# A change to a kernel

A Trainium2 kernel in raw Bass. Each change is traced through the code before it is run; then its result is given, and at the end why.

## The kernel

This version passes the check below. Parts that the changes do not touch are left out, as marked.

~~~python
from collections import namedtuple
from contextlib import ExitStack
import concourse.bass as bass
from concourse import mybir
P = 128
PER = 8
GE = P * PER
UNROLL = 4
COPIES = 4
HALF = PER // 2
WIN = 64
EPS = 1e-5
SLOPE = 0.2
UNIT = 4
# ... lines 15 to 33 left out
RING = 8
BITS = 3
BATCH = 4
# ... lines 37 to 60 left out
def known(s):
    return isinstance(s, int)
def at_least(s, n):
    return (not known(s)) or s >= n
def count(s, u, unit, ahead=0):
    g, v = s + ahead, (u + ahead) % UNROLL
    if known(s):
        return unit * (g // UNROLL + 1)
    return (g - v) * (unit // UNROLL) + unit
def gnn_layer(nc, x, src, dst, edge, Wn, bn, Wq, bq, Wk, bk, Wv, bv, We, be, A1, b1, A2, b2,
# ... lines 71 to 80 left out
    NT = -(-N // P)
    WIDE = N - (P - 1) * NT
    NPAD = NT * P
    NBK = NT + 1
# ... lines 85 to 89 left out
    NU = NT * PASSES
# ... lines 91 to 107 left out
    with ExitStack() as ctx:
        def sb(name, shape, dt=F32):
            return ctx.enter_context(nc.sbuf_tensor(name, shape, dt))
        def sem(name):
            return ctx.enter_context(nc.semaphore(name))
        passed = sem("passed")
        eps = sb("eps", [P, 1])
        ident = sb("ident", [P, P])
        ident_b = sb("ident_b", [P, P], BF16)
# ... lines 117 to 145 left out
        with ExitStack() as st:
            def tmp(name, shape, dt=F32):
                return st.enter_context(nc.sbuf_tensor(name, shape, dt))
            def psum(name, shape):
                return st.enter_context(nc.psum_tensor(name, shape, F32))
# ... lines 151 to 223 left out
            with nc.Block() as block:
                @block.gpsimd
                def _(pool):
                    nc.gpsimd.memset(dgroup[:, CH - 1, :], 0).then_inc(made, 1)
                    nc.gpsimd.memset(eps[:], EPS).then_inc(made, 1)
                    nc.gpsimd.memset(ident[:], 0.0).then_inc(made, 1)
# ... lines 230 to 252 left out
                    nc.gpsimd.affine_select(out=edge_of, in_=edge_of, compare_op=ALU.is_ge, fill=0.0,
                                            base=0, pattern=[[-H, BATCH], [-COLS, UNIT]], channel_multiplier=1).then_inc(made, 1)
                    pool.wait_ge(made, N_FILLED + 6)
                    nc.gpsimd.affine_select(out=edge_of, in_=edge_of, compare_op=ALU.is_ge, fill=0.0,
                                            base=H - 1, pattern=[[H, BATCH], [COLS, UNIT]], channel_multiplier=-1).then_inc(made, 1)
# ... lines 258 to 260 left out
                    for h in range(2):
                        nc.gpsimd.iota(start_i[:, h, :], [[CAPS[h], NBK]], base=0, channel_multiplier=0).then_inc(made, 1)
# ... lines 263 to 281 left out
                def _(sp):
# ... lines 283 to 334 left out
                    sp.wait_ge(b2_in, 16 * UNIT * BATCH)
# ... lines 336 to 338 left out
                def _(pe):
# ... lines 340 to 343 left out
                    pe.transpose(ps_w[:, 0, 2 * P:2 * P + DE], we[:], ident[0:DE, 0:DE]).then_inc(w_turned, 1)
# ... lines 345 to 349 left out
                    pe.matmul(ps_w[:, 0, 0:P], bcol[:, 0:1].to_broadcast([P, P]), a1[:, 0, :], start=True, stop=True)
                    pe.matmul(ps_w[:, 0, P:2 * P], bcol[:, 1:2].to_broadcast([P, P]), a1[:, 1, :], start=True, stop=False)
                    pe.matmul(ps_w[:, 0, P:2 * P], bcol[:, 2:3].to_broadcast([P, P]), a1[:, 2, :], start=False,
                              stop=True).then_inc(w_made, 1)
                    def turn(s, u):
                        pe.wait_ge(xn_ready, s + 1)
                        if at_least(s, 2):
                            pe.wait_ge(hT_ready, s - 1)
                        for k in range(tiles(s)):
                            last = pe.transpose(ps_t[:, u % 2, k * P:(k + 1) * P], xn[:, u % 2, k, :], ident[:])
                        last.then_inc(turned, 1)
                    def project(s, u):
                        pe.wait_ge(hT_ready, s + 1)
                        if known(s) and s == 0:
# ... lines 364 to 371 left out
                    def step(s, u):
                        if upto_last(s + 1):
                            turn(s + 1, u + 1)
# ... lines 375 to 378 left out
                    for c in range(CH):
                        pe.matmul(ps_w[:, 0, c * P:(c + 1) * P], dmin[:, c:c + 1].to_broadcast([P, P]), ident[:],
                                  start=True, stop=True)
                        last = pe.matmul(ps_w[:, 1, c * P:(c + 1) * P], dspan[:, c:c + 1].to_broadcast([P, P]), ident[:],
# ... lines 383 to 385 left out
                def _(act):
# ... lines 387 to 407 left out
                    def copy_last(s, u):
# ... lines 409 to 411 left out
                        nc.scalar.activation(raw[:, u % 2, :], ps_m[:, NB - 1, :], ACT.Copy).then_inc(raw_ready, 1)
# ... lines 413 to 423 left out
                def _(dve):
                    def stats_of(s, u):
                        dve.wait_ge(x_in[u], count(s, u, 32) + (16 if u == 0 else 0))
# ... lines 427 to 458 left out
                    def constants():
# ... lines 460 to 466 left out
                        nc.vector.tensor_copy(ident_b[:], ident[:]).then_inc(ready, 1)
                        nc.vector.tensor_copy(before_b[:], tri_f[:]).then_inc(ready, 1)
                    def weights_of():
# ... lines 470 to 480 left out
                        for m in range(BATCH):
# ... lines 482 to 491 left out
                    def step(s, u):
                        if known(s) and LOOP_END < s <= LOOP_END + 2 * CH:
# ... lines 494 to 496 left out
                        if known(s) and s == -1:
# ... lines 498 to 500 left out
                        if known(s) and s == -2:
# ... lines 502 to 516 left out
        def group_edges(s):
            return TAIL0 if known(s) and s == LAST else s * GE
        def in_group(s, n):
            return (not known(s)) or 0 <= s + n < NG
# ... lines 521 to 523 left out
        def looped(eng, lo, hi, step):
            assert lo % UNROLL == 0 and (hi - lo) % UNROLL == 0
            with eng.Fori(0, (hi - lo) // UNROLL) as i:
# ... lines 527 to 529 left out
        def group_steps(eng, step):
            one_by_one(0, UNROLL, step)
            looped(eng, UNROLL, LOOPS_END, step)
            one_by_one(LOOPS_END, NG, step)
        INSIDE = DONE * NT
        def has_unit(o, i, k):
            return (not known(i)) or 0 <= i * o.units + k < o.u_total
        def past_unit(o, i, k):
            return (not known(i)) or i * o.units + k >= 0
# ... lines 539 to 542 left out
        def units_left(o, i):
            return o.units if not known(i) else min(o.units, o.u_total - i * o.units)
        def batch_size(o, i, k):
            return min(BATCH, units_left(o, i) - k // BATCH * BATCH)
        def ended(o, i, k):
            if not past_unit(o, i, k):
                return None
            i, k = unit_of(o, i, k)
            return (i, k) if k % BATCH == batch_size(o, i, k) - 1 else None
# ... lines 552 to 554 left out
        def spread_count(o, i, k):
            g = i * o.units + k
            if o.inside:
                return g + 1
# ... lines 559 to 577 stand in the diff
                sp.sem_inc(passed, 1)
            h, row = place_of(p, b)
            sp.dma_start(o.u_rows[:, r, :, :],
                         slots_tab[h][bass.ds(row, UNIT * P), :].rearrange("(c p) f -> p c f", p=P)[:, :, D:D + U0]).then_inc(o.u_in[r], 16)
            sp.dma_start(o.q_bits[:, r, :], qb_tab[bass.ds(b * P, P), :]).then_inc(o.u_in[r], 16)
        def spread_lo(pe, o, i, k):
            g, n, r = i * o.units + k, o.ps_lo.shape[1], o.lo_b.shape[1]
            pe.wait_ge(o.lo_ready, g + 1)
            if past_unit(o, i, k - n):
# ... lines 587 to 594 stand in the diff
            r, one = o.u_rows.shape[1], o.onehot.shape[1]
            pe.wait_ge(o.u_in[k % r], in_count(o, i, k))
            if past_unit(o, i, k - n):
                pe.wait_ge(o.mid_ready, g - (n - 1))
            for c in range(UNIT):
                pe.matmul(o.ps_z[:, k % n, c, :], o.u_rows[:, k % r, c, 1:U0], ident[:], is_transpose=True,
                          start=(c == 0), stop=False, skip_group_check=True)
            pe.wait_ge(o.one_ready, g + 1)
            for m in range(BITS):
# ... lines 604 to 611 stand in the diff
            pe.wait_ge(o.mid_ready, g + 1)
            if m == 0 and past_unit(o, i, k - 1):
                pe.wait_ge(o.raised_ready, batch_at(o, i, k))
            if k == 1 and o.ps_sum is o.ps_s and past_unit(o, i, -o.units):
                pe.wait_ge(o.scored, i)
# ... lines 617 to 624 stand in the diff
            at, w = first * UNIT, batch_size(o, i, k) * UNIT
            own = o.ps_sum is not o.ps_s
            pe.wait_ge(o.kept_ready, batch_at(o, i, k) + 1)
# ... lines 628 to 635 stand in the diff
            act.wait_ge(o.s_ready, heads_count(o, i, k))
            if past_unit(o, i, first - 1):
                act.wait_ge(o.kept_ready, batch_at(o, i, k))
            nc.scalar.activation(o.raised[:], o.ps_s[:, 0:P], ACT.Identity, bias=b2_at[:, 0:1]).then_inc(o.raised_ready, 1)
        def keep_heads(dve, o, i, k):
            first = k // BATCH * BATCH
            dve.wait_ge(o.raised_ready, batch_at(o, i, k) + 1)
            if past_unit(o, i, first - 1):
                dve.wait_ge(o.sum_made, sum_count(o, i, first - 1))
            nc.vector.scalar_tensor_tensor(o.kept[:], o.raised[:], SLOPE, o.raised[:], ALU.mult, ALU.max).then_inc(o.kept_ready, 1)
        def take_scores(dve, o, i):
            w = units_left(o, i) * UNIT
            at = bass.ds(i * (o.units * UNIT) + o.first * UNIT, w)
            dve.wait_ge(o.sum_made, sum_count(o, i, units_left(o, i) - 1))
            if o.inside:
                nc.vector.tensor_copy(score[:, at], o.ps_sum[:, P:P + w]).then_inc(o.scored, 1)
            else:
                dve.wait_ge(mask_chain, 2)
                nc.vector.tensor_tensor(score[:, at], o.ps_sum[:, P:P + w], weight[:, at], ALU.add).then_inc(o.scored, 1)
        def scale_z(act, o, i, k):
            g, n = i * o.units + k, o.low.shape[1]
            act.wait_ge(o.z_ready, z_count(o, i, k))
            if past_unit(o, i, k - n):
                act.wait_ge(o.mid_ready, g - (n - 1))
            nc.scalar.activation(o.low[:, k % n, :, :], o.ps_z[:, k % o.ps_z.shape[1], :, :], ACT.Copy, scale=SLOPE
                                 ).then_inc(o.low_ready, 1)
        def local_ids(dve, o, i, k):
            r, n = o.u_rows.shape[1], o.lo_b.shape[1]
            dve.wait_ge(o.u_in[k % r], in_count(o, i, k))
            if past_unit(o, i, k - n):
                dve.wait_ge(o.lo_spread, spread_count(o, i, k - n))
            nc.vector.tensor_copy(o.lo_b[:, k % n, :], o.u_rows[:, k % r, :, 0]).then_inc(o.lo_ready, 1)
        def one_of(dve, o, i, k):
            n = o.onehot.shape[1]
            dve.wait_ge(o.lo_spread, spread_count(o, i, k))
            if past_unit(o, i, k - n):
                dve.wait_ge(o.z_ready, z_count(o, i, k - n))
            nc.vector.tensor_scalar(o.onehot[:, k % n, :, :], o.ps_lo[:, k % o.ps_lo.shape[1], :, :], part[:, 0:1], None, ALU.is_equal
                                    ).then_inc(o.one_ready, 1)
        def leaky_z(dve, o, i, k):
            g, n = i * o.units + k, o.mid.shape[1]
            dve.wait_ge(o.low_ready, g + 1)
            if past_unit(o, i, k - n):
                dve.wait_ge(o.s_ready, heads_count(o, i, k - n))
            nc.vector.tensor_tensor(o.mid[:, k % n, :, :], o.low[:, k % o.low.shape[1], :, :], o.ps_z[:, k % o.ps_z.shape[1], :, :], ALU.max
                                    ).then_inc(o.mid_ready, 1)
        with ExitStack() as st:
            def tmp(name, shape, dt=F32):
                return st.enter_context(nc.sbuf_tensor(name, shape, dt))
            def psum(name, shape):
                return st.enter_context(nc.psum_tensor(name, shape, F32))
# ... lines 687 to 692 left out
            edges = tmp("edges", [P, UNROLL, PER, P])
            mixed = tmp("mixed", [P, 2, PER, P])
            hot = tmp("hot", [P, 2, PER, NBK], BF16)
            twos = tmp("twos", [P, 2, HALF, NBK], BF16)
            held = tmp("held", [P, PER, NBK + PER])
            alike = tmp("alike", [P, PER, PER])
            base = tmp("base", [P, NBK])
            slot_f = tmp("slot_f", [P, UNROLL, PER])
            slot_i = tmp("slot_i", [P, UNROLL, PER], I32)
# ... lines 702 to 712 stand in the diff
                       low=tmp("low0", [P, 1, UNIT, P]), mid=tmp("mid0", [P, 1, UNIT, P]),
# ... lines 714 to 724 stand in the diff
            edges_in = [sem(f"edges_in{u}") for u in range(UNROLL)]
            win_in = [sem(f"win_in{u}") for u in range(UNROLL)]
# ... lines 727 to 738 stand in the diff
            alike_ready = sem("alike_ready")
# ... lines 740 to 746 stand in the diff
            pass_seen = sem("pass_seen")
            ok_chain = sem("ok_chain")
# ... lines 749 to 759 left out
            LAST_BODY = bodies(o) - 1
            END = units_left(o, LAST_BODY) - 1
            HELD_UP = [START + UNROLL * ((NT // 2 * p - AHEAD) // UNROLL) for p in range(DONE)]
            CHECKED = [p for p in range(DONE) if p != MASKED]
            AT_CUT = (CUT - 1 - START) // UNROLL
            EIGHT = 2 * UNROLL
# ... lines 766 to 771 stand in the diff
                return o.q_bits[:, 2 * u:2 * u + 2, m * D:(m + 1) * D]
            def split_here(s, late):
                return (not known(s)) or 0 <= s - PREP - late < NQ
            def steady(eng, first, end, step):
                with eng.Fori(first, end) as i:
                    for j in range(UNROLL):
                        step(i * UNROLL + (START + j), j, [(i, 2 * j), (i, 2 * j + 1)])
            def quick(eng, step):
                with eng.Fori(0, FAST) as i:
# ... lines 781 to 786 left out
            def last_body(step):
                for j in range(3):
                    step(LOOPS_END + j, j, [(LAST_BODY, 2 * j), (LAST_BODY, 2 * j + 1)])
            def both_steps(eng, step):
                one_body(0, step)
                steady(eng, 1, STEADY, step)
                quick(eng, step)
                last_body(step)
            with nc.Block() as block:
                @block.sync
                def _(sp):
# ... lines 798 to 810 left out
                        sp.dma_start(slots_tab[h][bass.ds(b * CAPS[h] + FILLED[h] * P, TAILS[h] * P), :].rearrange("(p c) f -> p c f", p=P),
                                     no_row[:, 0:TAILS[h], :]).then_inc(emptied[h], 16)
# ... lines 813 to 825 stand in the diff
                    def load(s, u):
                        if in_group(s, 0):
# ... lines 828 to 839 left out
                    def load_prep(s, u):
# ... lines 841 to 843 left out
                            empty(s * 2 - 2 * PREP, 0)
                            empty(s * 2 - (2 * PREP - 1), 0)
# ... lines 846 to 852 stand in the diff
                            sp.wait_ge(scattered[u], 16 * PER * ((seen + UNROLL - 1 - u) // UNROLL))
                    def load_both(t, u, n, p, g, r, b):
                        load(t, u)
                        for e in range(2):
                            unit(g + e, (r + e) % RING, b + e, p)
# ... lines 858 to 875 left out
                    def load_fast(t, u, g, r, n):
                        load(t, u)
                        for e in range(n):
                            unit(g + e, (r + e) % RING, g + e - (DONE - 1) * NT, DONE - 1)
                    def load_quick():
                        g0, p = STEADY * BODY, DONE - 1
                        for j in range(EIGHT):
                            t = QUICK + j
                            load(t, j % UNROLL)
                            for g in range(g0 + 3 * j, g0 + 3 * j + 3):
                                if g == p * NT:
                                    wait_pass(p)
                                unit(g, g % RING, g % NT, g // NT)
# ... lines 889 to 891 left out
                        for j in range(3):
                            g = LAST_BODY * BODY + 2 * j
# ... lines 894 to 924 left out
                def _(pool):
                    def scatter(s, u, h):
                        pool.wait_ge(slot_ready, s + 1)
                        pool.wait_ge(lo_done, s + 1)
                        for k in range(0, HALF, 2):
                            pool.wait_ge(row_done, s * HALF + (k + 2))
# ... lines 931 to 935 left out
                    with pool.If(flag):
# ... lines 937 to 944 left out
                        one_by_one(LOOPS_END, NG, lambda s, u: scatter(s, u, 1))
                        for u in range(UNROLL):
# ... lines 947 to 961 stand in the diff
                            pe.wait_ge(based, s)
                        for j in range(HALF):
                            pe.matmul(ps_rank[:, 0:NBK], before_b[:], twos[:, u % 2, j, :], start=(j == 0), stop=False,
                                      skip_group_check=True)
# ... lines 966 to 972 stand in the diff
                        if k % 2 == 0:
                            pe.wait_ge(feats_ready, s * 2 + (k // 2 + 1))
                        if k >= 2 or at_least(s, 1):
# ... lines 976 to 1008 stand in the diff
                            heads(pe, o, *unit_of(o, i, k - 1))
                        if has_unit(o, i, k + 1):
# ... lines 1011 to 1053 stand in the diff
                                act.wait_ge(scattered[u], count(s, u, 16 * PER, -UNROLL))
# ... lines 1055 to 1061 stand in the diff
                    def middle_bits(n, u):
                        act.wait_ge(q_rest, n + 1)
                        nc.scalar.activation(bits_of(u, 1), staged(u), ACT.Copy).then_inc(q_mid, 1)
                    def top_bits(n, u):
                        act.wait_ge(q_in[u], count(n, u, 16))
                        if at_least(n, UNROLL):
# ... lines 1068 to 1080 stand in the diff
                        if split_here(s, 1):
                            middle_bits(s - (PREP + 1), (u - 1) % UNROLL)
                        if split_here(s, 0):
# ... lines 1084 to 1111 stand in the diff
                        one_by_one(PREP, PREP + UNROLL, prep_step)
                        looped(act, PREP + UNROLL, 60, prep_step)
                        one_by_one(60, 64, prep_step)
                        looped(act, 64, START, step)
                        both_steps(act, both)
                        raise_heads(act, o, LAST_BODY, END)
                @block.vector
                def _(dve):
                    def indices(c):
# ... lines 1121 to 1123 left out
                        first = base_neg[:, g0:g1].rearrange("p (g k) -> p g k", k=1).to_broadcast([P, n, PER])
# ... lines 1125 to 1135 left out
                        if c == NSEG - 1:
                            nc.vector.tensor_tensor(bkt_all[:, LAST, :], bkt_all[:, LAST, :], dump[:], ALU.max
                                                    ).then_inc(index_chain, 1)
# ... lines 1139 to 1145 stand in the diff
                                                ALU.is_equal).then_inc(onehot_ready, 1)
                    def buckets(s):
# ... lines 1148 to 1154 stand in the diff
                                                ALU.is_equal).then_inc(hot_ready, 1)
                        dve.wait_ge(hot_ready, s + 1)
                        nc.vector.tensor_tensor(twos[:, u % 2, :, :], hot[:, u % 2, 0:HALF, :], hot[:, u % 2, HALF:PER, :], ALU.add
                                                ).then_inc(twos_ready, 1)
                    def compare(s):
                        nc.vector.tensor_tensor(alike[:], buckets(s).rearrange("p (j o) -> p j o", o=1).to_broadcast([P, PER, PER]),
                                                buckets(s).rearrange("p (o j) -> p o j", o=1).to_broadcast([P, PER, PER]),
                                                ALU.is_equal).then_inc(alike_ready, 1)
                    def last_free(s):
                        if at_least(s, 1):
                            dve.wait_ge(slot_ready, s)
# ... lines 1166 to 1172 stand in the diff
                        dve.wait_ge(alike_ready, s + 1)
                        nc.vector.tensor_tensor(held[:, :, NBK:NBK + PER], alike[:], lower[:], ALU.mult).then_inc(held_ready, 1)
                        dve.wait_ge(full_ready, s + 1)
                        nc.vector.tensor_tensor(base[:], base[:], ps_rank[:, NBK:2 * NBK], ALU.add).then_inc(based, 1)
                        nc.vector.tensor_tensor(held[:, :, 0:NBK], full_p.rearrange("p (a b) -> p a b", a=1).to_broadcast([P, PER, NBK]),
# ... lines 1178 to 1180 left out
                    def slots(s, u, early, h):
                        if at_least(s, UNROLL):
                            dve.wait_ge(scattered[u], count(s, u, 16 * PER, -UNROLL))
# ... lines 1184 to 1245 left out
                    def unit(i, k):
                        if has_unit(o, i, k + 1):
                            one_of(dve, o, *unit_of(o, i, k + 1))
                        leaky_z(dve, o, i, k)
                        if ended(o, i, k - 1):
                            keep_heads(dve, o, *ended(o, i, k - 1))
                        if k == 1 and past_unit(o, i, -o.units):
                            take_scores(dve, o, i - 1)
                        if has_unit(o, i, k + 2):
                            local_ids(dve, o, *unit_of(o, i, k + 2))
                    def both(s, u, units, h):
                        if in_group(s, 2):
                            one_hot(s + 2, (u + 2) % UNROLL)
                        unit(*units[0])
                        if in_group(s, 2):
                            bucket(s + 2, (u + 2) % UNROLL)
                        for n in units[1:]:
                            unit(*n)
                        if known(s) and s + 1 == CUT:
                            begin_piece(1)
                        if in_group(s, 1):
# ... lines 1267 to 1274 left out
                    with dve.If(flag):
                        nc.vector.tensor_copy(iota_p, iota_f[:, 0:NBK]).then_inc(iota_there, 1)
# ... lines 1277 to 1320 left out
                        keep_heads(dve, o, LAST_BODY, END)
                        take_scores(dve, o, LAST_BODY)
# ... lines 1323 to 1341 left out
        def branches(eng, with_slots, with_gather):
            flag = eng.value_load(ok_i[0:1, 0:1], min_val=0, max_val=1)
            with eng.If(flag):
                with_slots()
            with eng.Else():
                with_gather()
        LEFT = -(-(NU - INSIDE) // LEFT_BODY)
        def score_steps(eng, step):
            for k in range(o.units):
                step(0, k)
            with eng.Fori(1, LEFT - 2) as i:
# ... lines 1353 to 1360 left out
        def unit_steps(eng, step):
# ... lines 1362 to 1365 left out
            with eng.Fori(1, FULL_PAIRS) as i:
# ... lines 1367 to 1369 left out
            with eng.Fori(FULL_PAIRS + 1, NT // 2 - 1) as i:
# ... lines 1371 to 1374 left out
        def has(i, k):
            return (not known(i)) or 0 <= i * PAIR + k < NU
        def past(i, k):
            return (not known(i)) or i * PAIR + k >= 0
# ... lines 1379 to 1384 left out
        with ExitStack() as st:
            def tmp(name, shape, dt=F32):
                return st.enter_context(nc.sbuf_tensor(name, shape, dt))
            def psum(name, shape):
                return st.enter_context(nc.psum_tensor(name, shape, F32))
            weight = tmp("weight", [P, NU * UNIT])
            inside = tmp("inside", [P, NU * UNIT])
# ... lines 1392 to 1414 left out
            with ExitStack() as ps1:
# ... lines 1416 to 1418 left out
                o = Scores(inside=False, units=LEFT_BODY, first=INSIDE, u_total=NU - INSIDE,
                           u_rows=tmp("u_rows", [P, LEFT_RING, UNIT, U0]), q_bits=tmp("q_bits", [P, LEFT_RING, BITS * D], BF16),
                           lo_b=tmp("lo_b", [P, 3, UNIT], BF16), onehot=tmp("onehot", [P, 3, UNIT, P], BF16),
                           low=tmp("low", [P, 3, UNIT, P]), mid=tmp("mid", [P, LEFT_RING, UNIT, P]),
                           raised=tmp("raised", [P, P]), kept=tmp("kept", [P, P]),
                           ps_lo=psum1("ps_lo", [P, 3, UNIT, P]), ps_z=psum1("ps_z", [P, 3, UNIT, P]), ps_s=psum1("ps_s", [P, 512]),
                           ps_sum=psum1("ps_sum", [P, 512]), u_in=[sem(f"u_in{r}") for r in range(2 * UNROLL)],
                           lo_ready=sem("lo_ready"), lo_spread=stepped, one_ready=sem("one_ready"), z_ready=stepped,
                           low_ready=sem("low_ready"), mid_ready=sem("mid_ready"), s_ready=stepped,
                           raised_ready=sem("raised_ready"), kept_ready=sem("kept_ready"), sum_made=stepped, scored=sem("scored"))
# ... lines 1429 to 1449 left out
        with ExitStack() as st:
            def tmp(name, shape, dt=F32):
                return st.enter_context(nc.sbuf_tensor(name, shape, dt))
            def psum(name, shape):
                return st.enter_context(nc.psum_tensor(name, shape, F32))
# ... lines 1455 to 1533 left out
        with nc.Block() as block:
            @block.sync
            def _(sp):
# ... lines 1537 to 1574 left out
                def load1(s, u):
                    e0 = group_edges(s)
                    if at_least(s, UNROLL):
                        sp.wait_ge(sl_turned, s - (UNROLL - 1))
                        sp.wait_ge(g_in[u], count(s, u, 32 * PER, -UNROLL))
# ... lines 1580 to 1583 left out
                def load2(s, u):
                    e0 = group_edges(s)
                    if at_least(s, UNROLL):
                        sp.wait_ge(src_float, s - (UNROLL - 1))
                        sp.wait_ge(kv_in[u], count(s, u, 16 * PER, -UNROLL))
# ... lines 1589 to 1611 left out
            def _(pool):
# ... lines 1613 to 1627 left out
                def gather1(s, u):
                    pool.wait_ge(s_in[u], count(s, u, 48))
# ... lines 1630 to 1638 left out
                def gather2(s, u):
                    pool.wait_ge(i_in[u], count(s, u, 32))
# ... lines 1641 to 1646 left out
                def scatter2(s, u):
                    pool.wait_ge(row_chain, s * 3 + 3)
                    for j in range(PER):
                        if j % HALF == 0:
                            pool.wait_ge(x_copied, s * 2 + (j // HALF + 1))
# ... lines 1652 to 1684 left out
            def _(pe):
# ... lines 1686 to 1713 left out
                def with_slots():
# ... lines 1715 to 1717 left out
                    make_z(pe, o, 0, 0).then_inc(stepped, 1)
# ... lines 1719 to 1721 left out
                    sum_heads(pe, o, LEFT - 2, o.units - 1).then_inc(stepped, 2)
                    heads_of(LEFT - 1, end).then_inc(stepped, 1)
                    sum_heads(pe, o, LEFT - 1, end).then_inc(stepped, 3)
                    unit_steps(pe, sum_step)
                def turn1(s, u):
                    pe.wait_ge(s_in[u], count(s, u, 48))
# ... lines 1728 to 1732 left out
                def z1(s, u):
                    pe.wait_ge(sl_edgeT, s + 1)
                    pe.wait_ge(g_in[u], count(s, u, 32 * PER))
# ... lines 1736 to 1790 left out
            def _(act):
# ... lines 1792 to 1858 left out
                def copy_edges(s, u):
# ... lines 1860 to 1862 left out
                    nc.scalar.activation(edgeT[:, u % 2, :, :], sp_e[:], ACT.Copy).then_inc(sl_edgeT, 1)
# ... lines 1864 to 1875 left out
                def prepare2(s, u):
                    act.wait_ge(i_in[u], count(s, u, 32))
# ... lines 1878 to 1881 left out
                    nc.scalar.activation(src_f[:, u, :], src_i[:, u, :], ACT.Copy).then_inc(src_float, 1)
                    nc.scalar.activation(w_now[:, u, :], sl_weight[:, bass.ds(s * PER, PER)], ACT.Copy).then_inc(w_ready, 1)
                def weigh2(s, u):
                    act.wait_ge(w_ready, s + 1)
                    act.wait_ge(kv_in[u], count(s, u, 16 * PER))
# ... lines 1887 to 1892 left out
                def copy_sums(s, u):
                    for b in range(2):
# ... lines 1895 to 1898 left out
                        nc.scalar.activation(summed[:, u, h0:h1, :], sp_x[:, h0:h1, :], ACT.Copy).then_inc(x_copied, 1)
# ... lines 1900 to 1925 left out
            def _(dve):
# ... lines 1927 to 1961 left out
                def find_last_top():
                    dve.wait_ge(o.scored, bodies(o))
# ... lines 1964 to 2139 left out
~~~

## The check

Each version is built for the chip and then run in the instruction-level simulator with its race detector on. The run must end, and the outputs must be finite and agree with the reference within bounds. A version can fail by a data race, a semaphore race, a deadlock, NaN or inf, wrong values, a read of memory that it has not written, or a refusal by the build. The simulator fills memory that was never written with NaN and refuses most reads of bytes that still belong to an earlier tile.

## Change 1, to the kernel above

~~~diff
--- before.py
+++ after.py
@@ -559,19 +559,17 @@
             return 1 if known(i) and g < 3 else g
         def heads_count(o, i, k):
             if o.inside:
-                return i * o.units + k + 1
+                return i * o.units + k + 3
             i, k = unit_of(o, i, k)
             return i * o.units + k // BATCH * BATCH + (batch_size(o, i, k) + 4)
         def z_count(o, i, k):
-            return i * o.units + k + (1 if o.inside else 2)
+            return i * o.units + k + 2
         def batch_at(o, i, k):
             i, k = unit_of(o, i, k)
             return i * (o.units // BATCH) + k // BATCH
         def sum_count(o, i, k):
-            if o.inside:
-                return batch_at(o, i, k) + 1
             i, k = unit_of(o, i, k)
-            return i * o.units + k // BATCH * BATCH + (batch_size(o, i, k) + 7)
+            return i * o.units + k // BATCH * BATCH + (batch_size(o, i, k) + (3 if o.inside else 7))
         def load_unit(sp, o, r, b, p, freed):
             if freed is not None:
                 sp.wait_ge(o.z_ready, freed)
@@ -587,8 +585,6 @@
                 pe.wait_ge(o.one_ready, g - (n - 1))
             for c in range(UNIT):
                 last = pe.matmul(o.ps_lo[:, k % n, c, :], o.lo_b[:, k % r, c:c + 1].to_broadcast([P, P]), ident_b[:], start=True, stop=True)
-            if o.inside:
-                last.then_inc(o.lo_spread, 1)
             return last
         def make_z(pe, o, i, k):
             g, n = i * o.units + k, o.ps_z.shape[1]
@@ -604,8 +600,6 @@
                 last = pe.matmul(o.ps_z[:, k % n, :, :].rearrange("p c e -> p (c e)"), o.q_bits[:, k % r, m * D:(m + 1) * D],
                                  o.onehot[:, k % one, :, :].rearrange("p c e -> p (c e)"), start=False,
                                  stop=(m == BITS - 1), skip_group_check=True)
-            if o.inside:
-                last.then_inc(o.z_ready, 1)
             return last
         def heads(pe, o, i, k):
             g, n, m = i * o.units + k, o.mid.shape[1], k % BATCH
@@ -617,8 +611,6 @@
             for c in range(UNIT):
                 last = pe.matmul(o.ps_s[c * COLS:(c + 1) * COLS, 0:P], a2_at[:, m, :], o.mid[:, k % n, c, :],
                                  start=(m == 0), stop=(m == batch_size(o, i, k) - 1), skip_group_check=True)
-            if o.inside:
-                last.then_inc(o.s_ready, 1)
             return last
         def sum_heads(pe, o, i, k):
             first = k // BATCH * BATCH
@@ -628,8 +620,6 @@
             if own and first == 0 and past_unit(o, i, -o.units):
                 pe.wait_ge(o.scored, i)
             last = pe.matmul(o.ps_sum[:, P + at:P + at + w], o.kept[:], same_edge[:, 0:w], start=own, stop=True, skip_group_check=True)
-            if o.inside:
-                last.then_inc(o.sum_made, 1)
             return last
         def raise_heads(act, o, i, k):
             first = k // BATCH * BATCH
@@ -702,11 +692,11 @@
             rows = tmp("rows", [P, UNROLL, PER, RW])
             limit = tmp("limit", [P, PER])
             least = tmp("least", [P, 6])
-            ps_e = psum("ps_e", [P, HALF, P])
+            ps_e = psum("ps_e", [P, 2, HALF, P])
             ps_row = psum("ps_row", [P, 2, 2, 2 * D])
             ps_rank = psum("ps_rank", [P, 512])
-            ps_dve = psum("ps_dve", [P, 512])
             ps_s0 = psum("ps_s0", [P, 512])
+            unit_made = sem("unit_made")
             o = Scores(inside=True, units=BODY, first=0, u_total=INSIDE,
                        u_rows=tmp("u_rows0", [P, RING, UNIT, U0]), q_bits=tmp("q_bits0", [P, RING, BITS * D], BF16),
                        lo_b=tmp("lo_b0", [P, 4, UNIT], BF16), onehot=tmp("onehot0", [P, 4, UNIT, P], BF16),
@@ -714,11 +704,11 @@
                        raised=tmp("raised0", [P, P]), kept=tmp("kept0", [P, P]),
                        ps_lo=psum("ps_lo0", [P, 1, UNIT, P]), ps_z=psum("ps_z0", [P, 1, UNIT, P]), ps_s=ps_s0, ps_sum=ps_s0,
                        u_in=[sem(f"u_in0_{r}") for r in range(RING)],
-                       lo_ready=sem("lo_ready0"), lo_spread=sem("lo_spread0"), one_ready=sem("one_ready0"), z_ready=sem("z_ready0"),
-                       low_ready=sem("low_ready0"), mid_ready=sem("mid_ready0"), s_ready=sem("s_ready0"),
-                       raised_ready=sem("raised_ready0"), kept_ready=sem("kept_ready0"), sum_made=sem("sum_made0"), scored=sem("scored0"))
-            iota_p = ps_dve[:, 0:NBK]
-            full_p = ps_dve[:, NBK:2 * NBK]
+                       lo_ready=sem("lo_ready0"), lo_spread=unit_made, one_ready=sem("one_ready0"), z_ready=unit_made,
+                       low_ready=sem("low_ready0"), mid_ready=sem("mid_ready0"), s_ready=unit_made,
+                       raised_ready=sem("raised_ready0"), kept_ready=sem("kept_ready0"), sum_made=unit_made, scored=sem("scored0"))
+            iota_p = ps_rank[:, 2 * NBK:3 * NBK]
+            full_p = ps_rank[:, 3 * NBK:4 * NBK]
             index_in = sem("index_in")
             emptied = [sem("emptied0"), sem("emptied1")]
             early_seen = sem("early_seen")
@@ -727,12 +717,11 @@
             padded = sem("padded")
             iota_there = sem("iota_there")
             index_chain = sem("index_chain")
-            half_turned = sem("half_turned")
+            begun = sem("begun")
             feats_ready = sem("feats_ready")
             onehot_ready = sem("onehot_ready")
             hot_ready = sem("hot_ready")
             twos_ready = sem("twos_ready")
-            rank_made = sem("rank_made")
             full_ready = sem("full_ready")
             based = sem("based")
             held_ready = sem("held_ready")
@@ -740,7 +729,7 @@
             slot_chain = sem("slot_chain")
             slot_ready = sem("slot_ready")
             limit_ready = sem("limit_ready")
-            row_made = sem("row_made")
+            rows_made = sem("rows_made")
             row_done = sem("row_done")
             lo_done = sem("lo_done")
             base_set = sem("base_set")
@@ -766,6 +755,16 @@
             FAST = (LOOPS_END - QUICK) // EIGHT
             assert START % UNROLL == 0 and (LOOPS_END - QUICK) % EIGHT == 0 and NG - LOOPS_END == 3
             assert STEADY * BODY + 3 * EIGHT * FAST + 6 == INSIDE and NT // 2 * (DONE - 1) + START == QUICK + 2
+            def wait_turned(eng, s):
+                if known(s) and s == 0:
+                    eng.wait_ge(begun, 1)
+                else:
+                    eng.wait_ge(rows_made, s * 2 - 1)
+            def wait_ranked(eng, s):
+                if known(s) and s == 0:
+                    eng.wait_ge(begun, 1)
+                else:
+                    eng.wait_ge(rows_made, s * 2)
             def staged(u):
                 return o.u_rows[:, u, :, :].rearrange("p c f -> p (c f)")[:, 0:2 * D].rearrange("p (t f) -> p t f", t=2)
             def bits_of(u, m):
@@ -813,13 +812,13 @@
                     def load_edges(s, u):
                         e0 = group_edges(s)
                         if at_least(s, UNROLL):
-                            sp.wait_ge(half_turned, s * 2 - 2 * (UNROLL - 1))
+                            wait_turned(sp, s - UNROLL)
                             sp.sem_inc(passed, 1)
                         sp.dma_start(edges[:, u, :, 0:DE], edge[bass.ds(e0, GE), :].rearrange("(p j) f -> p j f", p=P)
                                      ).then_inc(edges_in[u], 16)
                     def load_window(s, u):
                         if at_least(s, UNROLL):
-                            sp.wait_ge(row_made, s * HALF - (UNROLL - 1) * HALF)
+                            sp.wait_ge(rows_made, s * 2 - 2 * (UNROLL - 1))
                         sp.sem_inc(passed, 1)
                         row = sp.value_load(base_i[0:1, bass.ds(s, 1)], min_val=0, max_val=N - WIN)
                         sp.dma_start(win[DE:P, u, :], kv_tab[bass.ds(row, WIN), :]).then_inc(win_in[u], 16)
@@ -846,7 +845,7 @@
                         if split_here(s, 5):
                             store_q(s - (PREP + 5), (u - 1) % UNROLL)
                     def unit(g, r, b, p):
-                        load_unit(sp, o, r, b, p, None if known(g) and g < RING else g - (RING - 1))
+                        load_unit(sp, o, r, b, p, None if known(g) and g < RING else g - (RING - 2))
                     def wait_pass(p):
                         seen = CUT if p == MASKED else HELD_UP[p] + 1
                         for u in range(UNROLL):
@@ -947,15 +946,14 @@
                             pool.wait_ge(scattered[u], 16 * PER * ((NG + UNROLL - 1 - u) // UNROLL))
                 @block.tensor
                 def _(pe):
-                    def turn_half(s, u, b):
-                        if b == 0:
-                            pe.wait_ge(edges_in[u], count(s, u, 16))
-                            pe.wait_ge(onehot_ready, s + 1)
-                        if b or at_least(s, 1):
-                            pe.wait_ge(feats_ready, s * 2 + b)
-                        for k in range(HALF):
-                            last = pe.transpose(ps_e[:, k, :], edges[:, u, HALF * b + k, :], ident[:])
-                        last.then_inc(half_turned, 1)
+                    def turn(s, u):
+                        pe.wait_ge(edges_in[u], count(s, u, 16))
+                        pe.wait_ge(onehot_ready, s + 1)
+                        if at_least(s, 1):
+                            pe.wait_ge(feats_ready, s * 2)
+                        for k in range(PER):
+                            last = pe.transpose(ps_e[:, k // HALF, k % HALF, :], edges[:, u, k, :], ident[:])
+                        return last
                     def rank(s, u):
                         pe.wait_ge(twos_ready, s + 1)
                         if at_least(s, 1):
@@ -966,7 +964,7 @@
                         for j in range(HALF):
                             last = pe.matmul(ps_rank[:, NBK:2 * NBK], ones_b[:], twos[:, u % 2, j, :], start=False,
                                              stop=(j == HALF - 1), skip_group_check=True)
-                        last.then_inc(rank_made, 1)
+                        return last
                     def make_rows(s, u, k):
                         if k == 0:
                             pe.wait_ge(win_in[u], count(s, u, 16))
@@ -976,33 +974,28 @@
                             pe.wait_ge(row_done, s * HALF + (k - 1))
                         for j in (2 * k, 2 * k + 1):
                             last = pe.matmul(ps_row[:, k % 2, j % 2, :], mixed[:, u % 2, j, :], win[:, u, :], start=True, stop=True)
-                        last.then_inc(row_made, 1)
+                        if k % 2:
+                            last.then_inc(rows_made, 1)
                     def step(s, u):
-                        more = in_group(s, 1)
-                        if more:
-                            turn_half(s + 1, (u + 1) % UNROLL, 0)
+                        turn(s + 1, (u + 1) % UNROLL)
                         make_rows(s, u, 0)
                         make_rows(s, u, 1)
-                        if more:
-                            turn_half(s + 1, (u + 1) % UNROLL, 1)
+                        rank(s + 1, (u + 1) % UNROLL)
                         make_rows(s, u, 2)
-                        if more:
-                            rank(s + 1, (u + 1) % UNROLL)
                         make_rows(s, u, 3)
                     def keep_warm():
                         for k in range(HALF):
                             pe.matmul(o.ps_z[:, 0, k, :], ident[:], ident[:], start=True, stop=True)
                     def warm_step(s, u):
-                        turn_half(s + 1, (u + 1) % UNROLL, 0)
+                        turn(s + 1, (u + 1) % UNROLL)
                         make_rows(s, u, 0)
                         make_rows(s, u, 1)
                         keep_warm()
-                        turn_half(s + 1, (u + 1) % UNROLL, 1)
                         keep_warm()
+                        rank(s + 1, (u + 1) % UNROLL)
                         make_rows(s, u, 2)
-                        rank(s + 1, (u + 1) % UNROLL)
+                        make_rows(s, u, 3)
                         keep_warm()
-                        make_rows(s, u, 3)
                         keep_warm()
                     def unit(i, k):
                         if past_unit(o, i, k - 1):
@@ -1011,43 +1004,39 @@
                             spread_lo(pe, o, *unit_of(o, i, k + 1))
                         if ended(o, i, k - 2):
                             sum_heads(pe, o, *ended(o, i, k - 2))
-                        make_z(pe, o, i, k)
+                        make_z(pe, o, i, k).then_inc(unit_made, 1)
                     def both(s, u, units):
                         v, more, late = (u + 1) % UNROLL, in_group(s, 1), len(units) // 2
                         if more:
-                            turn_half(s + 1, v, 0)
+                            turn(s + 1, v)
                         make_rows(s, u, 0)
-                        unit(*units[0])
                         make_rows(s, u, 1)
-                        for n in units[1:late]:
-                            unit(*n)
-                        if more:
-                            turn_half(s + 1, v, 1)
-                        make_rows(s, u, 2)
-                        for n in units[late:]:
+                        for n in units[:late]:
                             unit(*n)
                         if more:
                             rank(s + 1, v)
+                        make_rows(s, u, 2)
                         make_rows(s, u, 3)
+                        for n in units[late:]:
+                            unit(*n)
                     flag = pe.value_load(local_i[0:1, 0:1], min_val=0, max_val=1)
                     with pe.If(flag):
-                        turn_half(0, 0, 0)
-                        turn_half(0, 0, 1)
-                        rank(0, 0)
+                        turn(0, 0)
+                        rank(0, 0).then_inc(begun, 1)
                         one_by_one(0, UNROLL, step)
                         looped(pe, UNROLL, START - UNROLL, warm_step)
                         one_by_one(START - UNROLL, START, step)
-                        spread_lo(pe, o, 0, 0)
+                        spread_lo(pe, o, 0, 0).then_inc(unit_made, 1)
                         both_steps(pe, both)
-                        heads(pe, o, LAST_BODY, END)
-                        sum_heads(pe, o, LAST_BODY, END)
+                        heads(pe, o, LAST_BODY, END).then_inc(unit_made, 1)
+                        sum_heads(pe, o, LAST_BODY, END).then_inc(unit_made, 1)
                 @block.scalar
                 def _(act):
-                    def copy_feats(s, u, b):
-                        if b == 0 and at_least(s, 2):
-                            act.wait_ge(row_made, s * HALF - HALF)
-                        act.wait_ge(half_turned, s * 2 + (b + 1))
-                        nc.scalar.activation(mixed[:, u % 2, HALF * b:HALF * (b + 1), :], ps_e[:], ACT.Copy).then_inc(feats_ready, 1)
+                    def copy_feats(s, u):
+                        wait_turned(act, s)
+                        for b in range(2):
+                            nc.scalar.activation(mixed[:, u % 2, HALF * b:HALF * (b + 1), :], ps_e[:, b, :, :], ACT.Copy
+                                                 ).then_inc(feats_ready, 1)
                     def copy_rows(s, u, k):
                         if k == 0:
                             if at_least(s, UNROLL):
@@ -1055,7 +1044,7 @@
                             act.wait_ge(hot_ready, s + 1)
                             nc.scalar.activation(rows[:, u, :, D], lo_all[:, bass.ds(s, 1), :].rearrange("p a j -> p (a j)"),
                                                  ACT.Copy).then_inc(lo_done, 1)
-                        act.wait_ge(row_made, s * HALF + (k + 1))
+                        act.wait_ge(rows_made, s * 2 + (k // 2 + 1))
                         nc.scalar.activation(
                             rows[:, u, 2 * k:2 * k + 2, 0:2 * U0].rearrange("p j (a c) -> p j a c", a=2)[:, :, :, 0:D],
                             ps_row[:, k % 2, :, :].rearrange("p j (a c) -> p j a c", a=2), ACT.Copy).then_inc(row_done, 1)
@@ -1068,13 +1057,9 @@
                             act.wait_ge(q_out[u], count(n, u, 16, -UNROLL))
                         nc.scalar.activation(bits_of(u, 0), staged(u), ACT.Copy).then_inc(q_top, 1)
                     def step(s, u):
-                        more = in_group(s, 1)
-                        if more:
-                            copy_feats(s + 1, (u + 1) % UNROLL, 0)
                         copy_rows(s, u, 0)
                         copy_rows(s, u, 1)
-                        if more:
-                            copy_feats(s + 1, (u + 1) % UNROLL, 1)
+                        copy_feats(s + 1, (u + 1) % UNROLL)
                         copy_rows(s, u, 2)
                         copy_rows(s, u, 3)
                     def prep_step(s, u):
@@ -1084,28 +1069,24 @@
                             top_bits(s - PREP, u)
                         step(s, u)
                     def unit(i, k):
+                        scale_z(act, o, i, k)
                         if ended(o, i, k - 1):
                             raise_heads(act, o, *ended(o, i, k - 1))
-                        scale_z(act, o, i, k)
                     def both(s, u, units):
-                        v, more, late = (u + 1) % UNROLL, in_group(s, 1), len(units) // 2
-                        if more:
-                            copy_feats(s + 1, v, 0)
+                        late = len(units) // 2
                         copy_rows(s, u, 0)
-                        unit(*units[0])
                         copy_rows(s, u, 1)
-                        for n in units[1:late]:
+                        for n in units[:late]:
                             unit(*n)
-                        if more:
-                            copy_feats(s + 1, v, 1)
+                        if in_group(s, 1):
+                            copy_feats(s + 1, (u + 1) % UNROLL)
                         copy_rows(s, u, 2)
+                        copy_rows(s, u, 3)
                         for n in units[late:]:
                             unit(*n)
-                        copy_rows(s, u, 3)
                     flag = act.value_load(local_i[0:1, 0:1], min_val=0, max_val=1)
                     with act.If(flag):
-                        copy_feats(0, 0, 0)
-                        copy_feats(0, 0, 1)
+                        copy_feats(0, 0)
                         act.wait_ge(padded, 1)
                         one_by_one(0, UNROLL, step)
                         looped(act, UNROLL, PREP, step)
@@ -1139,7 +1120,7 @@
                             dve.wait_ge(index_chain, 4 * c + 5)
                     def one_hot(s, u):
                         if at_least(s, UNROLL):
-                            dve.wait_ge(half_turned, s * 2 - 2 * (UNROLL - 1))
+                            wait_turned(dve, s - UNROLL)
                         nc.vector.tensor_tensor(edges[:, u, :, DE:P],
                                                 iota_p[:, 0:WIN].rearrange("p (a b) -> p a b", a=1).to_broadcast([P, PER, WIN]),
                                                 rel_all[:, bass.ds(s, 1), :].rearrange("p a (j o) -> p (a j) o", o=1).to_broadcast([P, PER, WIN]),
@@ -1148,7 +1129,7 @@
                         return bkt_all[:, bass.ds(s, 1), :].rearrange("p a j -> p (a j)")
                     def bucket(s, u):
                         if at_least(s, 2):
-                            dve.wait_ge(rank_made, s - 1)
+                            wait_ranked(dve, s - 2)
                         nc.vector.tensor_tensor(hot[:, u % 2, :, :],
                                                 iota_p.rearrange("p (a b) -> p a b", a=1).to_broadcast([P, PER, NBK]),
                                                 buckets(s).rearrange("p (j o) -> p j o", o=1).to_broadcast([P, PER, NBK]),
@@ -1166,7 +1147,7 @@
                         nc.vector.tensor_scalar(limit[:], buckets(s), float(CAPS[0]), float(FILLED[0] * P - 1), ALU.mult, ALU.add
                                                 ).then_inc(limit_ready, 1)
                     def pick(s, u):
-                        dve.wait_ge(rank_made, s + 1)
+                        wait_ranked(dve, s)
                         if at_least(s, 1):
                             dve.wait_ge(based, s)
                         nc.vector.tensor_tensor(full_p, ps_rank[:, 0:NBK], base[:], ALU.add).then_inc(full_ready, 1)
~~~

### Trace

1. Hunks in order.
- Counts: inside `heads_count` = g+3, `z_count` = g+2, inside `sum_count` = batch start + size + 3.
- Four `then_inc` removed from `spread_lo`, `make_z`, `heads`, `sum_heads`.
- PSUM: `ps_e` becomes [P,2,HALF,P]; `ps_dve` removed; `iota_p`, `full_p` move into `ps_rank` columns 2·NBK to 4·NBK.
- `unit_made` replaces `lo_spread`, `z_ready`, `s_ready`, `sum_made`; `begun` and `rows_made` replace `half_turned`, `rank_made`, `row_made`.
- New `wait_turned`, `wait_ranked`.
- SP: `load_edges`, `load_window`, `unit` waits recounted.
- PE: `turn` does 8 transposes with no increment; `rank` loses its increment; `rows_made` rises at k = 1, 3; steps reordered; `unit_made` rises on `make_z`.
- ACT: `copy_feats` copies both halves; `copy_rows` waits on `rows_made`; `scale_z` now precedes `raise_heads`.
- DVE: `one_hot`, `bucket`, `pick` use the new waits.

2. PSUM space. Before: `ps_e` 1 bank (4·128·4 = 2048 B), `ps_row` 2 banks if D = 128, `ps_rank`, `ps_dve`, `ps_s0`, `ps_lo0`, `ps_z0` one each: 8. After: `ps_e` +1, `ps_dve` −1, total unchanged. 4·NBK ≤ 512 needs NBK ≤ 128; N is not printed. `iota_p` is written by `tensor_copy(iota_p, iota_f[:, 0:NBK])` before its reads on DVE.

3. `rows_made`. PE step s: turn(s+1), rows 0 and 1 (value 2s+1), rank(s+1), rows 2 and 3 (2s+2). The Trainium skill, TensorE: Matmul & The Clock Gate, states that matmuls end in program order, so an increment on a later matmul covers earlier ones.
- `wait_turned(s)` = 2s−1 = 2(s−1)+1: after turn(s). For s = 1: 1. Correct.
- `wait_ranked(s)` = 2s = 2(s−1)+2: after rank(s). Correct.
- `load_window(4)` waits 8−6 = 2: window 0 fully used.
- `copy_rows(s,k)` waits 2s+1 for k = 0, 1 and 2s+2 for k = 2, 3.
- `make_rows(s,2)` waits `row_done` 4s+1, `make_rows(s,3)` waits 4s+2; ACT gives both after 2s+1 alone. No cycle.
- `copy_feats(s+1)` overwrites `mixed` slot (s+1)%2, last read by `make_rows(s−1,3)` at value 2s; it waits 2s+1. The removed `row_made` wait is covered.
- `turn(s+1)` waits `feats_ready` 2s+2, given by `copy_feats(s)` in ACT step s−1. `ps_e` reuse is guarded.

4. `unit_made`. `spread_lo(0,0)` gives 1; `make_z(g)` gives g+2, matching `z_count`. PE unit g runs heads(g−1), spread_lo(g+1), sum_heads, make_z(g).
- heads(g) is covered at (g+1)+2 = g+3. Matches.
- spread_lo(g) is covered at (g−1)+2 = g+1, the unchanged `spread_count`.
- sum_heads of the batch ending at e runs in unit e+2: e+4 = first + size + 3. For first = 0, size 4: 7.
- Tail, last unit L: heads gives L+3, sum_heads L+4. Both match.
- SP `g − (RING − 2)`: g = 8 waits 2 = make_z(0). Correct.

5. Can the later counts form a cycle? make_z(g) waits `mid_ready` g (leaky_z(g−1)) and `one_ready` g+1 (one_of(g), first in DVE unit g−1, needing count g+1). leaky_z(g) waits heads(g−1) = g+2. ACT unit g: scale_z(g) at g+2, then raise_heads(g−1) at g+2. keep_heads in DVE unit g needs that raise; sum_heads in PE unit g+1 needs keep_heads. heads(g) with m = 0 in PE unit g+1 needs the same raise. Each wait points to an earlier unit or, within the same unit, from ACT to PE or from DVE to PE or ACT. In `both`, DVE `bucket(s+2)` needs 2s only; rank(s+1) needs `twos` made in DVE step s−1. DVE's second unit, with two units, comes late on PE, after `make_rows(s,3)`, which needs `row_done` from ACT's first two copies; those precede ACT's units. The chain advances.

6. Bank conflicts among the unit banks. `ps_s0`: ACT `raise_heads` reads, DVE `take_scores` reads. take_scores(i−1) at k = 1 waits on sum_heads, which waited `kept_ready`, which followed the raise. The next raise needs heads after `pe.wait_ge(o.scored, i)`. heads(i,0) into the same bank runs in PE unit 1, before sum_heads and make_z(1), whose increment frees take_scores; heads(i,1) waits `scored`. Ordered. `ps_z`: `keep_warm` writes precede any reader.

7. New sharing of `ps_rank`. The Trainium skill, PSUM — Partial Sum Buffer, states that two engines on one bank × quadrant at once collide, even at disjoint columns, and advises guarding by bank. `ps_rank` [P,512] fp32 is one bank. PE writes it in rank(s+1), which waits `twos_ready` s+2 and `based` s+1. Besides the first `tensor_copy` into `iota_p`, DVE now also touches it in these places:
- `one_hot` and `bucket` read `iota_p`.
- `pick` writes `full_p`.
- After `based`, the `held` instruction reads `full_p`.

8. Is the `full_p` read ordered against rank? The printed lines are:
`tensor_tensor(base[:], base[:], ps_rank[:, NBK:2 * NBK], ALU.add).then_inc(based, 1)`
`tensor_tensor(held[:, :, 0:NBK], full_p.rearrange(...)...`
The read of `full_p` comes after the instruction that raises `based` to s+1 in pick(s). rank(s+1) waits on that value and on `twos_ready` s+2. In DVE `both(s)`, `bucket(s+2)` precedes the `in_group(s, 1)` part, so twos(s+1) was made one step before pick(s)'s successor, and in step s−1 bucket(s+1) precedes pick(s). Concretely, step 1: bucket(3), then pick(2) raises `based` to 3; rank(3) needs `twos_ready` 4 and `based` 3, both met, while the `held` read of `full_p` is still to run. In PE step 2, nothing before rank(3) waits on that read through a printed line: `turn(3)` waits `onehot_ready` 4, given earlier; `row_done` comes from ACT, which waits `hot_ready` and `scattered` of four groups back. The call sites of `pick` (lines 1267 to 1274 and the earlier DVE step) are left out. Whatever their place, `based` rises before the read, so only a later DVE increment could order it.

9. The `iota_p` reads show the same gap. `one_hot(s+2)` in DVE step s waits `wait_turned(s−2)` = 2s−5, and `bucket(s+2)` waits `wait_ranked(s)` = 2s. rank(s+1) completes at 2s+2. Neither wait covers it, and rank(s+1) waits on nothing from DVE step s: `based` s+1 and `twos_ready` s+2 come from step s−1. For s = 64: DVE reads `iota_p` after value 128 at most while PE writes the bank between 129 and 130. Previously those reads lay in `ps_dve`, a bank that PE never wrote, so the old waits were never built to guard them. The columns are disjoint, the bank is shared, all 128 partitions are used.

10. Accumulation bits: rank's `start=(j == 0)` clears bits only, so `iota_p` and `full_p` data survive. Values are unaffected by that.

11. Weighing. The recounted semaphores agree at first, middle and last trips, and no cycle was found. The one open fault is the unordered PE write of `ps_rank` against DVE reads of `iota_p` and `full_p` in that bank, present in every group step from the first ones. It is a lack of ordering on every schedule. The remaining doubt is whether the detector judges by bank or by bytes; the check names bank conflicts among its races. The forecast is a data race as a PSUM bank conflict on `ps_rank`.

Verdict before the run: it fails with a data race (chance of passing: 22 in 100).

### Result

The version failed with a data race.

~~~text
PsumBankConflict: PSUM bank conflict (core 0): PE WRITE(ps_rank) and the earlier DVE READ(ps_rank) both use PSUM bank 4, partitions 0-31, and nothing orders them: the earlier instruction is DVE instruction #453 and engine PE is only synchronized with DVE instructions through #451.
Prior Instruction I-12916 : DVE TensorTensor out=[dt.bfloat16@hot_set+792:[[1584, 128], [1, 792]]] in=[dt.float32@ps_rank_set+198:[[512, 128], [0, 8], [1, 99]], dt.bfloat16@bkt_all_set+8:[[3224, 128], [1, 8], [0, 99]]] op=AluOpType.is_equal  update:S[hot_ready]++1
Current Instruction I-8798 :  PE Matmult wait:S[twos_ready]>=1 out=[dt.float32@ps_rank_set:[[512, 128], [1, 99]]] in=[dt.bfloat16@twos_set:[[792, 128], [1, 99]], dt.bfloat16@before_b_set:[[128, 128], [1, 128]]] start_tensor_calc=True stop_tensor_calc=False tile_size=(128, 128) tile_position=(0, 0) 
~~~

## Trying a fix

Step 9 found this gap. DVE I-12916 is `bucket(1)`, reading `iota_p` at `ps_rank_set+198`; PE I-8798 is the first matmul of `rank(0)`, waiting only `twos_ready` 1. Step 8's `full_p` shares the fault. Both can get storage outside every PE-written bank; all eight banks are taken, so SBUF.

~~~diff
--- before.py
+++ after.py
@@ -708,6 +708,7 @@
                        low_ready=sem("low_ready0"), mid_ready=sem("mid_ready0"), s_ready=unit_made,
                        raised_ready=sem("raised_ready0"), kept_ready=sem("kept_ready0"), sum_made=unit_made, scored=sem("scored0"))
-            iota_p = ps_rank[:, 2 * NBK:3 * NBK]
-            full_p = ps_rank[:, 3 * NBK:4 * NBK]
+            dve_own = tmp("dve_own", [P, 2 * NBK])
+            iota_p = dve_own[:, 0:NBK]
+            full_p = dve_own[:, NBK:2 * NBK]
             index_in = sem("index_in")
             emptied = [sem("emptied0"), sem("emptied1")]
~~~

With `iota_p` and `full_p` in SBUF, DVE touches `ps_rank` only for the sums that `rank` makes, and `based` guards those. The DVE order and its waits stay as they were. New risks: 792 more bytes per partition of SBUF whose total is not printed, and a hidden fault in the recounted waits, such as `wait_turned` with a loop-held `s` of zero, which would wait for -1. The first-use counts otherwise agree, so a pass is likely. Chance of passing: 78 in 100.

The patched version was refused by the build.

~~~text
AssertionError: ran out of SBUF while allocating tensor dve_own (dt.float32[128, 198]); need 792B, have 736B (base=228608, top=229344)
  line 2119, in kernel: gnn_layer(nc, *args)
  line 710, in gnn_layer: dve_own = tmp("dve_own", [P, 2 * NBK])
  line 674, in tmp: return st.enter_context(nc.sbuf_tensor(name, shape, dt))
~~~

### A second try, on top of the first

The build stops before any race can be judged, so the first try's cause is untested; its patch fell short on space. `dve_own` is float32[128, 198]: 198·4 = 792 B per partition against the 736 B left, 56 B too many. Hence NBK = 99. The columns need not both be float32. `iota_p` copies `iota_f[:, 0:NBK]`, by its name and its use against bucket numbers likely the integers 0 to 98, which bf16 holds exactly; it then takes 99·2 = 198 B. `full_p` adds `base` to rank counts that can exceed 256, so it keeps float32, 99·4 = 396 B. Together 594 B, below 736 B. Both tensors still leave `ps_rank`, since `rank(0)` orders itself after neither `iota_p` read, and a PSUM bank is not free.

~~~diff
--- before.py
+++ after.py
@@ -708,7 +708,8 @@
                        low_ready=sem("low_ready0"), mid_ready=sem("mid_ready0"), s_ready=unit_made,
                        raised_ready=sem("raised_ready0"), kept_ready=sem("kept_ready0"), sum_made=unit_made, scored=sem("scored0"))
-            dve_own = tmp("dve_own", [P, 2 * NBK])
-            iota_p = dve_own[:, 0:NBK]
-            full_p = dve_own[:, NBK:2 * NBK]
+            iota_own = tmp("iota_own", [P, NBK], BF16)
+            full_own = tmp("full_own", [P, NBK])
+            iota_p = iota_own[:, 0:NBK]
+            full_p = full_own[:, 0:NBK]
             index_in = sem("index_in")
             emptied = [sem("emptied0"), sem("emptied1")]
~~~

594 B leaves 142 B of the 736, less any padding, so both tensors should fit unless a left-out line allocates more in this stage. The cast happens in the existing `tensor_copy`, and the `hot` comparison already mixes float32 with bf16, so values should hold. The PE and DVE no longer share a bank through these columns. The recounted waits, `wait_turned` at a loop-held zero among them, are still unproved by a run. Chance of passing: 76 in 100.

The patched version passed the check.

The pass confirms that `ps_rank` was the only bank conflict the check reached, that 594 B fit, and that bf16 gave values within bounds; that `iota_f` holds integers was read from its name and use. The patched version was not run on a chip. It cures the fault, adds no wait, and gives up SBUF space. The last cause's "neither `iota_p` read" is false: `twos_ready` 1 covers `bucket(0)`, and `onehot_ready` 1, on which `turn(0)` waits before `rank(0)`, covers `one_hot(0)`. The uncovered read in the message is `bucket(1)`. Moving `full_p` was not tested alone.

## Why change 1 failed

Two engines may not use one PSUM bank × quadrant unordered, even at disjoint columns: the message shows it, and so does the Trainium skill, PSUM — Partial Sum Buffer. Before the change `iota_p` and `full_p` lay in `ps_dve`, where no printed PE line writes, so their reads needed no order against `rank`. By that page a chip would raise `PSUM_COLLISION` and could return wrong reads if the two overlap in time (not run).

The trace in hindsight. Step 9 decided it, on the rule in step 7. Step 9 worked the gap at s = 64, while the message shows it at the first trip, where `wait_ranked` is skipped under `at_least(s, 2)`.

Step 11 is false in one clause: the printed check lists a data race and a semaphore race but does not name bank conflicts; the message shows that the detector reports them, which settles that step's doubt. Step 2's open number is settled as well: NBK = 99, so 4·99 = 396 ≤ 512 columns, and the build accepted the banks.

Step 8 rested on left-out call sites of `pick`. No run reached its fault, the `full_p` read after `based`, and the patched version moves `full_p` out of the bank too. The pass bears out the recounted semaphores of steps 3 to 5 in the simulator.

To carry over. When a change moves an engine's PSUM operand into spare columns of a bank that another engine uses, check every access to it against every access of the other engines to the same quadrants of that bank, here the matmuls of `rank`, starting with the first trips where guarded waits are skipped. Disjoint columns give no protection within a bank and quadrant.
